# A change to a kernel

A Trainium2 kernel in raw Bass. Each change is traced through the code before it is run; then its result is given, and at the end why.

## The inputs

From the reference program:

~~~python
kernel_name = 'mk_adj_preln_d2_adj_r2_984c3d'
~~~

The reference program's inputs, by name, type and shape:

~~~text
x: float32 [32, 256, 128]
adj: float32 [256, 256]
L0_gnn_W1: float32 [256, 128]
L0_gnn_b1: float32 [256]
L0_gnn_g1: float32 [256]
L0_gnn_be1: float32 [256]
L0_gnn_W2: float32 [128, 256]
L0_gnn_b2: float32 [128]
L0_gnn_g2: float32 [128]
L0_gnn_be2: float32 [128]
L1_gnn_Wg0: float32 [128, 128]
L1_gnn_bg0: float32 [128]
L1_gnn_Wg1: float32 [128, 128]
L1_gnn_bg1: float32 [128]
L1_gnn_Wih: float32 [4, 512, 128]
L1_gnn_Whh: float32 [4, 512, 128]
L1_gnn_bih: float32 [4, 512]
L1_gnn_bhh: float32 [4, 512]
~~~

## The kernel

This version passes the check below. Parts that the changes do not touch are left out, as marked.

~~~python
import concourse.bass as bass
from concourse import mybir
from contextlib import ExitStack
F32 = mybir.dt.float32
F32R = mybir.dt.float32r
ALU = mybir.AluOpType
ACT = mybir.ActivationFunctionType
AX = mybir.AxisListType
P = 128
KIB = 1024
def gnn_lstm_kernel(nc, x, adj, W1, b1, g1, be1, W2, b2, g2, be2,
                    Wg0, bg0, Wg1, bg1, Wih, Whh, bih, bhh, out):
    B, N, D = x.shape
    TT = N // P
    HH = W1.shape[0] // P
    GB = 4
    NG = B // GB
    GC = GB * N
    BANK = 512
    CHUNKS = NG // 2
    CB = 2 * GB
    SKIP = Wih.shape[0]
    GATES = Wih.shape[1] // P
    RG = TT * GB
    EPS = 1e-5
    R_B1, R_G1, R_BE1 = 0, HH, 2 * HH
# ... lines 27 to 29 left out
    R_BG = R_BHH + SKIP * GATES
    ROWS = R_BG + 2
    ctx = ExitStack()
    with ctx:
# ... lines 34 to 41 left out
        NMAT = 2 * SKIP - 1
# ... lines 43 to 46 left out
        z1 = at("z1", [P, HH, NG, GC], F32, AT_Z)
        h_hi = at("h_hi", [P, CHUNKS, CB * N], F32R, AT_Z)
        h_lo = at("h_lo", [P, CHUNKS, CB * N], F32R, AT_Z + 32 * KIB)
        z2 = at("z2", [P, NG, GC], F32, AT_Z2)
        agg_hi = at("agg_hi", [P, 2, GC], F32R, AT_Z2)
        agg_lo = at("agg_lo", [P, 2, GC], F32R, AT_Z2 + 8 * KIB)
# ... lines 53 to 55 left out
        raw_2 = at("raw_2", [P, HH * P], F32, AT_Z2 + 28 * KIB)
        raw_g = at("raw_g", [P, 2, D], F32, AT_Z2 + 29 * KIB)
        raw_v = at("raw_v", [ROWS, D], F32, AT_Z2 + 31 * KIB)
        normed2 = at("normed2", [P, 2, TT, GB, D], F32, AT_Z2)
        w1_hi = at("w1_hi", [P, HH, P], F32R, AT_Z2 + 22 * KIB)
        w1_lo = at("w1_lo", [P, HH, P], F32R, AT_Z2 + 23 * KIB)
        adj_t = at("adj_t", [P, TT, N], F32, AT_Z2 + 24 * KIB)
        mid_hi = at("mid_hi", [P, CHUNKS, BANK], F32R, AT_Z2)
        mid_lo = at("mid_lo", [P, CHUNKS, BANK], F32R, AT_Z2 + 8 * KIB)
        cell = at("cell", [P, CHUNKS, BANK], F32, AT_Z2 + 16 * KIB)
# ... lines 66 to 68 left out
        wl_hi = at("wl_hi", [P, NMAT, GATES, P], F32R, AT_WL)
        wl_lo = at("wl_lo", [P, NMAT, GATES, P], F32R, AT_WL + NMAT * 2 * KIB)
        normed = at("normed", [P, 2, TT, GB, D], F32, AT_Y)
        y_col = at("y_col", [P, 2, GC], F32, AT_Y)
        s_hi = at("s_hi", [P, 2, GC], F32R, AT_S)
        s_lo = at("s_lo", [P, 2, GC], F32R, AT_S + 8 * KIB)
        r_hi = at("r_hi", [P, 2, GC], F32R, AT_R)
        r_lo = at("r_lo", [P, 2, GC], F32R, AT_R + 8 * KIB)
        gate = at("gate", [P, SLOTS, GATES, BANK], F32, AT_Y)
        st1 = at("st1", [P, HH, 2 * NG, 6], F32, AT_R + 15 * KIB)
        st2 = at("st2", [P, 2 * NG, 6], F32, AT_Y)
        w2_t = at("w2_t", [P, HH, P], F32, AT_R + 14 * KIB)
        raw_a = at("raw_a", [P, TT, N], F32, AT_Z + 48 * KIB)
        a_norm = at("a_norm", [P, TT, N], F32, AT_Z + 50 * KIB)
        raw_1 = at("raw_1", [P, HH, D], F32, AT_Z + 52 * KIB)
        ahat_t = at("ahat_t", [P, TT, N], F32, AT_Z + 54 * KIB)
        lnst1 = at("lnst1", [P, CHUNKS, 2 * RG, 6], F32, AT_Z + 60 * KIB)
        lnt1 = at("lnt1", [P, CHUNKS, 6, 2 * RG], F32, AT_Z + 62 * KIB)
        w1_t = at("w1_t", [P, HH, P], F32, AT_Z + 56 * KIB)
        s_t = at("s_t", [P, 2, GC], F32, AT_S)
        agg_t = at("agg_t", [P, 2, GC], F32, AT_Z2)
        raw_l = at("raw_l", [P, NMAT, GATES, D], F32, AT_R)
# ... lines 91 to 95 left out
        ident = sb("ident", [P, P])
# ... lines 97 to 102 left out
        vec = sb("vec", [P, ROWS])
        lbias = sb("lbias", [P, SKIP * GATES])
        mv = sb("mv", [P, 3, 2])
        sc_a = sb("sc_a", [P, 3])
        sh_a = sb("sh_a", [P, 3])
        deg = sb("deg", [P, 5, TT])
        bnt = sb("bnt", [P, 4, HH])
# ... lines 110 to 113 left out
        rstd1 = sb("rstd1", [P, CHUNKS, 2 * RG])
        shift1 = sb("shift1", [P, CHUNKS, 2 * RG])
        rstd = sb("rstd", [P, 2, RG])
        shift = sb("shift", [P, 2, RG])
        ps = ctx.enter_context(nc.psum_tensor("ps", [P, 8, BANK], F32))
        def both(first):
            return ps[:, first:first + 2, :].rearrange("p a c -> p (a c)")
        def sem(name):
            return ctx.enter_context(nc.semaphore(name))
        ld_adj, ld_w1, ld_w, ld_vec, ld_lstm = (sem(n) for n in ("ld_adj", "ld_w1", "ld_w", "ld_vec", "ld_lstm"))
        EARLY = 3
        LOADS = [(0, GB // 2), (GB // 2, GB // 2), (GB, GB)] + [(c * CB, CB) for c in range(1, CHUNKS)]
        ld_x = [sem(f"ld_x{n}") for n in range(len(LOADS))]
        BATCHES = [(g * GB, GB) for g in range(EARLY, 4)] + [(c * CB, CB) for c in range(2, CHUNKS)]
        FIRST_STATS = 2 * EARLY + len(BATCHES)
        FIRST_TILES = NG + EARLY
        FIRST_TAILS = NG - EARLY
        const_ready = sem("const_ready")
        adj_ps, adj_sb = sem("adj_ps"), sem("adj_sb")
        sums_ps = sem("sums_ps")
        scaled, ahat_ps = sem("scaled"), sem("ahat_ps")
        ahat_head, ahat_ready = sem("ahat_head"), sem("ahat_ready")
        w1_ps, w1_head, w1_ready = sem("w1_ps"), sem("w1_head"), sem("w1_ready")
        vec_ps, w2_ps, w2_sb = sem("vec_ps"), sem("w2_ps"), sem("w2_sb")
        early_ps, early_sb = sem("early_ps"), sem("early_sb")
        w1_whole, ahat_whole = sem("w1_whole"), sem("ahat_whole")
        rs_ps = sem("rs_ps")
        rs_read = sem("rs_read")
        whole_bank = sem("whole_bank")
        seeded_1, seeded_2 = sem("seeded_1"), sem("seeded_2")
        ident_ready = sem("ident_ready")
        wl_ps, wl_head, wl_done = sem("wl_ps"), sem("wl_head"), sem("wl_done")
        step = sem("step")
        pstep = sem("pstep")
        var_ready, root_ready = sem("var_ready"), sem("root_ready")
        st_ready, stat_ready = sem("st_ready"), sem("stat_ready")
# ... lines 150 to 155 stand in the diff
        y_ready, y_ps, x1_ready = sem("y_ready"), sem("y_ps"), sem("x1_ready")
        n_ready, n_head, n_tail = sem("n_ready"), sem("n_head"), sem("n_tail")
        agg2_ps, agg2_head, agg2_tail = (sem(n) for n in ("agg2_ps", "agg2_head", "agg2_tail"))
        r_ps, r_head, r_tail = sem("r_ps"), sem("r_head"), sem("r_tail")
        u_ps, u_head, u_tail = sem("u_ps"), sem("u_head"), sem("u_tail")
        h_ps, h_head, h_tail = sem("h_ps"), sem("h_head"), sem("h_tail")
        gates_ps = sem("gates_ps")
        gates_sb = sem("gates_sb")
        c_ready, tc_ready, h_done = sem("c_ready"), sem("tc_ready"), sem("h_done")
        even_ready, odd_ready = sem("even_ready"), sem("odd_ready")
        out_ps, row_ready = sem("out_ps"), sem("row_ready")
        out_done = sem("out_done")
        ACT_TILES = RG // 4
        HB = GB // 2
        def half_rows(v, h):
            return v.rearrange("p (t b) -> p t b", b=GB)[:, :, h * HB:(h + 1) * HB]
        def half_tiles(v, h):
            return v[:, :, h * HB:(h + 1) * HB, :]
        def batch_rows(first, graphs):
            return slice(first % CB // GB * RG, (first % CB + graphs) // GB * RG)
        def half_of_group(v, h):
            return half_tiles(v.rearrange("p (t b d) -> p t b d", t=TT, b=GB), h)
        STEPS = []
        for w in range(1, SKIP + 1):
            windows = N // w
            parts = -(-windows * CB // BANK)
            for part in range(parts):
                first, end = (-(-windows * k // parts) for k in (part, part + 1))
                for s in range(w):
                    STEPS.append((w, s, first, end - first))
# ... lines 186 to 209 left out
        final_unit = (CHUNKS - 1, LAST)
        UNIT, PIECE, ROW_BANK = {}, {}, {}
# ... lines 212 to 232 left out
        def gate_half_at(f, half):
            return GATE_AT[UNIT[final_unit], f] + half * GATES
        def columns(half):
            return slice(half * (BANK // 2), (half + 1) * (BANK // 2))
# ... lines 237 to 240 left out
        def cell_of(c, n):
            w, s, first, count = STEPS[n]
            if w == 1:
                return gate[:, UNIT[c, n] % SLOTS, 0, 0:count * CB]
            return cell[:, c, 0:count * CB]
# ... lines 246 to 256 left out
        def _(sp):
            def load_x(n):
                first, graphs = LOADS[n]
                sp.dma_start(x_row[:, first:first + graphs, :, :],
                             x[first:first + graphs, :, :].rearrange("b (p t) d -> p b t d", t=TT)).then_inc(ld_x[n], 16)
# ... lines 262 to 270 left out
            for w in range(SKIP):
                sp.dma_start(raw_l[:, w, :, :], Wih[w].rearrange("(q p) d -> p q d", p=P)).then_inc(ld_lstm, 16)
            for w in range(1, SKIP):
                sp.dma_start(raw_l[:, SKIP + w - 1, :, :], Whh[w].rearrange("(q p) d -> p q d", p=P)).then_inc(ld_lstm, 16)
            for row, v in ((R_B1, b1), (R_G1, g1), (R_BE1, be1)):
                sp.dma_start(raw_v[row:row + HH, :], v.rearrange("(k p) -> k p", p=P)).then_inc(ld_vec, 16)
            for row, v in ((R_B2, b2), (R_G2, g2), (R_BE2, be2)):
                sp.dma_start(raw_v[row:row + 1, :], v.rearrange("(k p) -> k p", p=P)).then_inc(ld_vec, 16)
            for row, v in ((R_BG, bg0), (R_BG + 1, bg1)):
                sp.dma_start(raw_v[row:row + 1, :], v.rearrange("(k p) -> k p", p=P)).then_inc(ld_vec, 16)
            for row, v in ((R_BIH, bih), (R_BHH, bhh)):
                sp.dma_start(raw_v[row:row + SKIP * GATES, :], v.rearrange("w (q p) -> (w q) p", p=P)).then_inc(ld_vec, 16)
# ... lines 283 to 289 left out
        def _(pool):
            pool.memset(ident[:, :], 0.0).then_inc(const_ready, 1)
# ... lines 292 to 297 left out
            links = {"value": 0}
            def link(instruction):
                links["value"] = links["value"] + 1
                instruction.then_inc(pstep, 1)
                pool.wait_ge(pstep, links["value"])
# ... lines 303 to 333 left out
            for g in range(EARLY):
                c, k = divmod(g, 2)
                rows = slice(k * RG, (k + 1) * RG)
                for h in range(2):
# ... lines 338 to 341 left out
                    link(pool.tensor_tensor(root_, v, minus_half, ALU.pow))
# ... lines 343 to 351 left out
            for n, (first, graphs) in enumerate(BATCHES):
                c, rows = first // CB, batch_rows(first, graphs)
                half_r, v4, less_mean2 = (lnt1[:, c, t, rows] for t in (2, 4, 5))
                pool.wait_ge(st_ready, 2 * EARLY + n + 1)
                link(pool.tensor_tensor(half_r, v4, powers[:, 0:v4.shape[-1]], ALU.pow))
                pool.tensor_tensor(shift1[:, c, rows], less_mean2, half_r, ALU.mult)
                pool.tensor_scalar(rstd1[:, c, rows], half_r, 2.0, None, ALU.mult).then_inc(stat_ready, 1)
                pool.wait_ge(stat_ready, 2 * EARLY + n + 1)
                for g in range(first // GB, (first + graphs) // GB):
                    rows = slice(g % 2 * RG, (g % 2 + 1) * RG)
                    normalise(normed, EARLY + g, g, rstd1[:, c, rows], shift1[:, c, rows], max(0, g - 2 - EARLY + 1))
            root(1, bnt[:, 1, 0:HH], bnt[:, 0, 0:HH])
            root(2, bnt[:, 1, 0:1], bnt[:, 0, 0:1])
            for h in range(2):
# ... lines 366 to 368 left out
                link(pool.tensor_tensor(root_, v, minus_half, ALU.pow))
# ... lines 370 to 376 left out
            for g in range(1, NG):
# ... lines 378 to 381 left out
        def _(pe):
# ... lines 383 to 386 left out
            def aggregate(k, a_hi, a_lo, done, graphs=range(GB)):
                for b in graphs:
                    for m in range(TT):
                        rows = slice((m * GB + b) * D, (m * GB + b + 1) * D)
# ... lines 391 to 393 left out
            def early_aggregate(g):
                k = g % 2
                for h in range(2):
# ... lines 397 to 399 left out
                    for b in range(h * HB, (h + 1) * HB):
                        for m in range(TT):
                            rows = slice((m * GB + b) * D, (m * GB + b + 1) * D)
# ... lines 403 to 405 left out
            def early_product(g):
                for c in range(2):
                    cols = slice(c * BANK, (c + 1) * BANK)
                    pe.wait_ge(early_sb, 2 * g + c + 1)
                    for hh in range(HH):
                        if g:
                            pe.wait_ge(z1_sb, 2 * (g - 1) + hh + 1)
                        last = pe.matmul(ps[:, 4 + 2 * hh + c, :], w1_t[:, hh, :], agg_t[:, g % 2, cols],
                                         start=True, stop=True)
                        if c:
                            last.then_inc(z1_ps, 1)
            def weights_1(g, hh, c):
                cols = slice(c * BANK, (c + 1) * BANK)
                return three(ps[:, 4 + 2 * hh + c, :], w1_hi[:, hh, :], w1_lo[:, hh, :],
                             agg_hi[:, g % 2, cols], agg_lo[:, g % 2, cols], True, True)
            def aggregate_1(g):
                pe.wait_ge(n_tail, g - EARLY + 1)
                if g - 2 < EARLY:
                    pe.wait_ge(early_sb, 2 * (g - 2) + 2)
                else:
                    pe.wait_ge(agg_tail, g - 2 - EARLY + 1)
                aggregate(g % 2, ahat_hi, ahat_lo, agg_ps)
            def first_product(g):
                pe.wait_ge(agg_tail, g - EARLY + 1)
                for hh in range(HH):
                    pe.wait_ge(z1_sb, 2 * (g - 1) + hh + 1)
                    for c in range(2):
                        last = weights_1(g, hh, c)
                    last.then_inc(z1_ps, 1)
            pe.wait_ge(const_ready, 3)
            pe.wait_ge(ld_adj, 16)
            for t in range(TT):
                for n in range(TT):
                    last = pe.matmul(ps[:, 7, t:t + 1], raw_a[:, n, t:N:TT], ones[:, 0:1], start=n == 0, stop=n == TT - 1)
            last.then_inc(sums_ps, 1)
            for m in range(TT):
                for n in range(TT):
                    last = pe.transpose(ps[:, 0, m * N + n * P:m * N + (n + 1) * P],
                                        raw_a[:, n, m:N:TT], ident[:, :])
            last.then_inc(adj_ps, 1)
            pe.wait_ge(scaled, 1)
            for m in range(TT):
                for n in range(TT):
                    last = pe.transpose(ps[:, 4 + m, n * P:(n + 1) * P],
                                        a_norm[:, n, m:N:TT], ident[:, :])
                last.then_inc(ahat_ps, 1)
            pe.wait_ge(ld_w1, 16)
            for k in range(HH):
                last = pe.transpose(ps[:, 6, k * P:(k + 1) * P], raw_1[:, k, :], ident[:, :])
            last.then_inc(w1_ps, 1)
            pe.wait_ge(ahat_whole, TT)
            pe.wait_ge(adj_sb, 1)
            early_aggregate(0)
            pe.wait_ge(w1_whole, 1)
            for g in range(1, EARLY):
                early_product(g - 1)
                early_aggregate(g)
            pe.wait_ge(ahat_ready, 1)
            pe.wait_ge(w1_ready, 1)
            aggregate_1(EARLY)
            early_product(EARLY - 1)
# ... lines 467 to 475 stand in the diff
                last = pe.transpose(ps[:, 6, k * P:(k + 1) * P], raw_2[:, k * P:(k + 1) * P], ident[:, :])
            last.then_inc(w2_ps, 1)
            for m in range(TT):
                last = pe.matmul(ps[:, 7, 0:N], ones[:, :], adj_t[:, m, :], start=m == 0, stop=m == TT - 1)
            last.then_inc(rs_ps, 1)
            def transpose_lstm(first, count):
                for n in range(first, first + count):
                    for q in range(GATES):
                        last = pe.transpose(ps[:, n % 4, q * P:(q + 1) * P], raw_l[:, n, q, :], ident[:, :])
                    last.then_inc(wl_ps, 1)
            pe.wait_ge(ld_lstm, 16 * NMAT)
# ... lines 487 to 507 stand in the diff
                                     start=hh == 0, stop=hh == HH - 1, skip_group_check=True)
                last.then_inc(z2_ps, 1)
            pe.wait_ge(wl_done, 4)
            transpose_lstm(4, NMAT - 4)
            def rows_again(k, bank):
                for t in range(TT):
                    for b in range(GB):
                        last = pe.transpose(ps[:, bank + t, b * D:(b + 1) * D],
                                            y_col[:, k, b * N + t:(b + 1) * N:TT], ident[:, :])
                last.then_inc(y_ps, 1)
            for h in range(2):
                pe.wait_ge(y_ready, h + 1)
                for t in range(TT):
                    for b in range(HB):
                        first = (h * HB + b) * N + t
                        last = pe.transpose(ps[:, 4 + h, (t * HB + b) * D:(t * HB + b + 1) * D],
                                            y_col[:, 0, first:first + N - t:TT], ident[:, :])
                last.then_inc(y_ps, 1)
            pe.wait_ge(y_ready, 3)
            pe.wait_ge(z2_sb, 2 + NG)
# ... lines 528 to 531 left out
            pe.wait_ge(wl_done, NMAT)
# ... lines 533 to 547 left out
            def first_weights(i, k):
                pe.wait_ge(seeded_1, 2 * i + k + 1)
                for c in range(2):
                    pe.wait_ge(agg2_tail, 2 * (2 * i + k) + c + 1)
                    dst = ps[:, 4 + 2 * k + c, :]
                    cols = slice(c * BANK, (c + 1) * BANK)
                    three(dst, wg_hi[:, 0, :], wg_lo[:, 0, :], s_hi[:, k, cols], s_lo[:, k, cols],
                          False, True).then_inc(r_ps, 1)
            def second_weights(i, k, rows_too):
                if rows_too:
                    pe.wait_ge(x1_ready, 2 * i + 5 + k + 1)
                for n in range(GB * TT):
                    if n % 4 == 0:
                        pe.wait_ge(r_tail, 2 * (2 * i + k) + n // 4 + 1)
                    cols = slice(n // TT * N + n % TT, (n // TT + 1) * N, TT)
                    dst = ps[:, 2 * k + n // 4, (n % 4) * P:(n % 4 + 1) * P]
                    pe.matmul(dst, r_hi[:, k, cols], wg_hi[:, 1, :], start=True, stop=False, skip_group_check=True)
                    pe.matmul(dst, r_hi[:, k, cols], wg_lo[:, 1, :], start=False, stop=False, skip_group_check=True)
                    last = pe.matmul(dst, r_lo[:, k, cols], wg_hi[:, 1, :], start=False, stop=True, skip_group_check=True)
                    if n % 4 == 3:
                        last.then_inc(u_ps, 1)
            def second_aggregate(i, k):
                pe.wait_ge(seeded_2, 2 * i + k + 1)
                for b in range(GB):
                    if b % 2 == 0:
                        pe.wait_ge(u_tail, 2 * (2 * i + k) + b // 2 + 1)
                    for m in range(TT):
                        cols = slice(b * N + m * P, b * N + (m + 1) * P)
                        last = three(ps[:, 4 + 2 * k + b // 2, (b % 2) * N:(b % 2 + 1) * N],
                                     s_hi[:, k, cols], s_lo[:, k, cols],
# ... lines 578 to 615 left out
            def last_unit():
                c, n = final_unit
                w, s, first, count = STEPS[n]
# ... lines 619 to 633 left out
            def unit(c, n, within):
                w, s, first, count = STEPS[n]
                u = UNIT[c, n]
                cols = count * CB
                x_hi, x_lo = (seq(t, c, w, s, first, count) for t in (h_hi, h_lo))
                if w == 1:
                    pe.wait_ge(h_tail, 2 + (2 * c + 2 if u < 2 else NG))
                    if u == 1:
                        pe.wait_ge(h_tail, 2 + NG - 1)
# ... lines 643 to 692 left out
        def _(act):
            def normalise(dst, n, i, k, rstd_, shift_, tiles):
                for m in range(RG - tiles, RG):
                    t, b = divmod(m, GB)
                    last = act.activation(dst[:, k, t, b, :], x_row[:, i * CB + (k * GB + b), t, :], ACT.Identity,
                                          bias=shift_[:, m:m + 1], scale=rstd_[:, m:m + 1])
# ... lines 699 to 704 left out
            def rows_head(src, n, k):
                act.wait_ge(n_ready, n + 1)
                act.activation(s_hi[:, k, :], src[:, k, :, :, :].rearrange("p t b d -> p (t b d)"),
                               ACT.Relu).then_inc(n_head, 1)
            def early_rows(g, h):
# ... lines 710 to 714 left out
                for b in range(h * HB, (h + 1) * HB):
                    m = k * RG + GB + b
                    last = act.activation(normed[:, k, 1, b, :], x_row[:, g * GB + b, 1, :], ACT.Identity,
                                          bias=shift1[:, c, m:m + 1], scale=rstd1[:, c, m:m + 1])
                last.then_inc(n_act, 1)
            def early_rows_out(g, h):
# ... lines 721 to 725 left out
                act.activation(half_of_group(s_t[:, k, :], h), half_tiles(normed[:, k, :, :, :], h),
                               ACT.Relu).then_inc(n_head, 1)
            def early_aggregate_out(g, h):
                cols = slice(h * BANK, (h + 1) * BANK)
                act.wait_ge(early_ps, 2 * g + h + 1)
                act.activation(agg_t[:, g % 2, cols], ps[:, 2 * (g % 2) + h, :], ACT.Copy).then_inc(early_sb, 1)
            def aggregate_head(g):
                act.wait_ge(agg_ps, g - EARLY + 1)
                act.activation(agg_hi[:, g % 2, :], both(2 * (g % 2)), ACT.Copy).then_inc(agg_head, 1)
            def hidden(g):
                for hh in range(HH):
                    act.wait_ge(z1_ps, 2 * g + hh + 1)
                    act.activation(z1[:, hh, g, :], both(4 + 2 * hh), ACT.Copy).then_inc(z1_sb, 1)
            def next_rows_1(g):
                c, k = divmod(g, 2)
                batch = [n for n, (first, graphs) in enumerate(BATCHES) if first <= g * GB < first + graphs][0]
                act.wait_ge(stat_ready, 2 * EARLY + batch + 1)
                if g - 2 < EARLY:
                    act.wait_ge(n_head, 2 * (g - 2) + 2)
                else:
                    act.wait_ge(n_tail, g - 2 - EARLY + 1)
                rows = slice(k * RG, (k + 1) * RG)
                normalise(normed, EARLY + g, c, k, rstd1[:, c, rows], shift1[:, c, rows], ACT_TILES)
                if g - 2 < EARLY:
                    act.wait_ge(early_ps, 2 * (g - 2) + 2)
                else:
                    act.wait_ge(agg_ps, g - 2 - EARLY + 1)
                rows_head(normed, EARLY + g, k)
            act.wait_ge(adj_ps, 1)
            for m in range(TT):
                last = act.activation(adj_t[:, m, :].rearrange("p (j s) -> p s j", s=TT),
                                      ps[:, 0, m * N:(m + 1) * N].rearrange("p (s j) -> p s j", s=TT), ACT.Copy)
# ... lines 758 to 760 left out
            act.activation(ahat_t[:, 0, :].rearrange("p (j s) -> p s j", s=TT),
                           ps[:, 4, 0:N].rearrange("p (s j) -> p s j", s=TT), ACT.Identity,
                           scale=dinv[:, 0:1]).then_inc(ahat_whole, 1)
# ... lines 764 to 767 left out
            act.activation(w1_t[:, :, :].rearrange("p k c -> p (k c)"), ps[:, 6, 0:HH * P], ACT.Copy).then_inc(w1_whole, 1)
# ... lines 769 to 775 left out
            act.activation(w1_hi[:, :, :], w1_t[:, :, :], ACT.Copy).then_inc(w1_head, 1)
            act.wait_ge(ahat_whole, TT)
            act.activation(ahat_hi[:, :, :], ahat_t[:, :, :], ACT.Copy).then_inc(ahat_head, 1)
            for g in range(2, EARLY):
                hidden(g - 2)
                for h in range(2):
                    early_rows(g, h)
                    early_aggregate_out(g - 1, h)
                    early_rows_out(g, h)
            hidden(EARLY - 2)
            next_rows_1(EARLY)
            for h in range(2):
                early_aggregate_out(EARLY - 1, h)
            next_rows_1(EARLY + 1)
            for g in range(EARLY, NG):
                aggregate_head(g)
                if g == EARLY:
                    hidden(g - 1)
                if g + 2 < NG:
# ... lines 795 to 811 stand in the diff
            act.activation(z2[:, NG - 1, :], both(6), ACT.Copy).then_inc(z2_sb, 1)
            act.wait_ge(bn2_ready, 1)
            def batchnormed(i, k):
                if i:
                    act.wait_ge(y_ps, 2 * i + k)
                if 2 * i + k == NG - 1:
                    act.wait_ge(z2_sb, 2 + NG)
                act.activation(y_col[:, k, :], z2[:, 2 * i + k, :], ACT.Identity,
                               bias=sh_a[:, 2:3], scale=sc_a[:, 2:3]).then_inc(y_ready, 1)
            def tanh_c(c, n):
                w, s, first, count = STEPS[n]
                u, cols = UNIT[c, n], count * CB
                act.wait_ge(c_ready, u + 1)
                act.activation(gate[:, u % SLOTS, 2, 0:cols], cell_of(c, n), ACT.Tanh).then_inc(tc_ready, 1)
            def last_gates_in(before):
                c, n = final_unit
                u, w = UNIT[c, n], STEPS[n][0]
                act.wait_ge(h_done, u - SLOTS + 1)
                g_ = gate[:, u % SLOTS, :, :]
                def taken(f, half):
                    act.wait_ge(gates_ps, gate_half_at(f, half))
                    col = (w - 1) * GATES + f
                    act.activation(g_[:, f, columns(half)], ps[:, half_bank(f, half), 0:BANK // 2],
                                   ACT.Tanh if f == 2 else ACT.Sigmoid,
                                   bias=lbias[:, col:col + 1]).then_inc(gates_sb, 1)
# ... lines 837 to 851 left out
            def gates_in(c, n, before):
                w, s, first, count = STEPS[n]
                cols, u = count * CB, UNIT[c, n]
                if u >= SLOTS:
                    act.wait_ge(h_done, u - SLOTS + 1)
                for f in gates_of(n):
                    act.wait_ge(gates_ps, GATE_AT[u, f])
                    col = (w - 1) * GATES + f
                    act.activation(gate[:, u % SLOTS, f, 0:cols], ps[:, bank_of(u, f), 0:cols],
                                   ACT.Tanh if f == 2 else ACT.Sigmoid,
                                   bias=lbias[:, col:col + 1]).then_inc(gates_sb, 1)
                    if f == 2 and before:
                        tanh_c(*before)
            def aggregated_head(i, k):
                act.wait_ge(agg2_ps, 2 * i + k + 2)
                for c in range(2):
                    act.activation(s_hi[:, k, c * BANK:(c + 1) * BANK], ps[:, 2 * k + c, :], ACT.Copy).then_inc(agg2_head, 1)
            def first_weights_head(i, k):
                for c in range(2):
                    act.wait_ge(r_ps, 2 * (2 * i + k) + c + 1)
                    act.activation(r_hi[:, k, c * BANK:(c + 1) * BANK], ps[:, 4 + 2 * k + c, :], ACT.Relu).then_inc(r_head, 1)
            def seed(layer, k, done):
                act.activation(both(4 + 2 * k).rearrange("p (b t) -> p b t", b=GB),
                               bias_rows[:, layer, :].unsqueeze(1).broadcast_to((P, GB, N)), ACT.Copy).then_inc(done, 1)
# ... lines 876 to 884 left out
            def second_weights_head(i, k):
                for c in range(2):
                    act.wait_ge(u_ps, 2 * (2 * i + k) + c + 1)
                    act.activation(s_hi[:, k, c * BANK:(c + 1) * BANK], ps[:, 2 * k + c, :], ACT.Copy).then_inc(u_head, 1)
            def layers_head(i, k):
                act.wait_ge(h_ps, 2 * i + k + 1)
                act.activation(of_group(h_hi, i, k), by_node(4 + 2 * k), ACT.Relu).then_inc(h_head, 1)
# ... lines 892 to 916 left out
            for h in range(2):
                cols = slice(h * BANK, (h + 1) * BANK)
                act.activation(y_col[:, 0, cols], z2[:, 0, cols], ACT.Identity,
                               bias=sh_a[:, 2:3], scale=sc_a[:, 2:3]).then_inc(y_ready, 1)
            batchnormed(0, 1)
            for n in range(5, NMAT):
                lstm_head(n, ps[:, n % 4, :])
            for k in range(2):
                batchnormed(1, k)
            for h in range(2):
                act.wait_ge(stat_ready, FIRST_STATS + h + 1)
                for b in range(h * HB, (h + 1) * HB):
                    m = GB + b
                    last = act.activation(normed2[:, 0, 1, b, :], x_row[:, b, 1, :], ACT.Identity,
                                          bias=shift[:, 0, m:m + 1], scale=rstd[:, 0, m:m + 1])
# ... lines 932 to 934 left out
                act.activation(s_hi[:, 0, :].rearrange("p (t b d) -> p t b d", t=TT, b=GB)[:, :, h * HB:(h + 1) * HB, :],
                               half_tiles(normed2[:, 0, :, :, :], h), ACT.Relu).then_inc(n_head, 1)
# ... lines 937 to 959 left out
            for i in range(1, CHUNKS):
                graph_layers(i, i + 1 < CHUNKS, i + 3 < CHUNKS, i == 1)
# ... lines 962 to 972 left out
        def _(dve):
            for s in (z2_sb, h_tail):
                dve.sem_inc(s, 2)
            links = {"value": 0}
            def link(instruction):
                links["value"] = links["value"] + 1
                instruction.then_inc(step, 1)
                dve.wait_ge(step, links["value"])
            def split(head, tail, src):
                link(dve.tensor_copy(head, src))
                return dve.tensor_tensor(tail, src, head.bitcast(F32), ALU.subtract)
            def rows_tail(src, n, k):
                dve.wait_ge(n_head, n + 1)
                dve.scalar_tensor_tensor(out=s_lo[:, k, :], in0=src[:, k, :, :, :].rearrange("p t b d -> p (t b d)"),
                                         scalar=0.0, in1=s_hi[:, k, :].bitcast(F32), op0=ALU.max,
                                         op1=ALU.subtract).then_inc(n_tail, 1)
            def row_stats(i, k):
                for t in range(TT):
                    for b in range(GB):
                        last = dve.bn_stats(lnst[:, k, t * GB + b, :], x_row[:, i * CB + (k * GB + b), t, :])
# ... lines 993 to 1000 stand in the diff
                dve.tensor_scalar(v, var, EPS, None, ALU.add).then_inc(var_ready, 1)
                if n == 1:
                    dve.wait_ge(vec_ps, 1)
                    link(dve.tensor_copy(vec[:, :], ps[:, 5, 0:ROWS]))
                bias, gamma, beta = (vec[:, r:r + width] for r in rows)
                link(dve.tensor_tensor(mu, mean, bias, ALU.add))
                link(dve.tensor_tensor(d, bias, mu, ALU.subtract))
                dve.wait_ge(root_ready, n + 1)
                link(dve.tensor_tensor(scale, root, gamma, ALU.mult))
                if width == 1:
                    dve.scalar_tensor_tensor(out=shift_, in0=d, scalar=scale, in1=beta, op0=ALU.mult,
                                             op1=ALU.add).then_inc(done, 1)
                else:
                    link(dve.tensor_tensor(d, d, scale, ALU.mult))
                    dve.tensor_tensor(shift_, d, beta, ALU.add).then_inc(done, 1)
            def row_tiles(g, graphs):
                ready = [n for n, (first, count) in enumerate(LOADS) if first <= g * GB + graphs[0] < first + count][0]
                dve.wait_ge(ld_x[ready], 16)
                c, k = divmod(g, 2)
                for b in graphs:
                    for t in range(TT):
                        last = dve.bn_stats(lnst1[:, c, k * RG + t * GB + b, :], x_row[:, g * GB + b, t, :])
                return last
            def early_stats(g, h):
                link(row_tiles(g, range(h * HB, (h + 1) * HB)))
            def early_affine(g, h):
                c, k = divmod(g, 2)
                rows = slice(k * RG, (k + 1) * RG)
                for t in range(TT):
                    for b in range(h * HB, (h + 1) * HB):
                        last = dve.bn_aggr(first_mv[:, t * GB + b, :], lnst1[:, c, k * RG + t * GB + b, :])
                link(last)
# ... lines 1033 to 1041 left out
            def batch_stats(n):
                first, graphs = BATCHES[n]
                for g in range(first // GB, (first + graphs) // GB):
                    last = row_tiles(g, range(GB))
                link(last)
                c, rows = first // CB, batch_rows(first, graphs)
# ... lines 1048 to 1052 left out
                link(dve.tensor_tensor(both_, stats[:, :, 2], stats[:, :, 5], ALU.add))
                dve.tensor_tensor(sq, diff, diff, ALU.mult)
                dve.tensor_scalar(less_mean2, mean2, -1.0, None, ALU.mult)
                link(dve.tensor_scalar(v4, both_, 4.0 / D, 4.0 * EPS, ALU.mult, ALU.add))
                dve.tensor_tensor(v4, v4, sq, ALU.add).then_inc(st_ready, 1)
            def aggregate_tail(g):
                dve.wait_ge(agg_head, g - EARLY + 1)
                dve.tensor_tensor(agg_lo[:, g % 2, :], both(2 * (g % 2)), agg_hi[:, g % 2, :].bitcast(F32),
                                  ALU.subtract).then_inc(agg_tail, 1)
            def hidden_stats(g):
                for hh in range(HH):
                    dve.wait_ge(z1_sb, 2 * g + hh + 1)
                    for c in range(2):
                        dve.bn_stats(st1[:, hh, 2 * g + c, :],
                                     z1[:, hh, g, c * BANK:(c + 1) * BANK]).then_inc(step, 1)
                        links["value"] = links["value"] + 1
# ... lines 1069 to 1072 left out
            for t in range(TT):
                last = dve.tensor_tensor(ahat_t[:, t, 0:P], raw_a[:, t, t:N:TT], ident[:, :], ALU.mult)
            link(last)
            link(dve.reduce_sum(diag, ahat_t[:, :, 0:P], axis=AX.X))
            link(dve.scalar_tensor_tensor(out=rest, in0=row, scalar=1.0, in1=diag, op0=ALU.add, op1=ALU.subtract))
# ... lines 1078 to 1082 left out
            for t in range(TT):
                block_ = raw_a[:, t, t:N:TT]
                last = dve.tensor_tensor(block_, block_, ident[:, :], ALU.add)
            link(last)
# ... lines 1087 to 1092 left out
            dve.tensor_scalar(ahat_t[:, 1, :].rearrange("p (j s) -> p s j", s=TT),
                              ps[:, 5, 0:N].rearrange("p (s j) -> p s j", s=TT), dinv[:, 1:2], None,
                              ALU.mult).then_inc(ahat_whole, 1)
            early_affine(0, 1)
            for g, h in [(g, h) for g in range(1, EARLY) for h in range(2)]:
                early_stats(g, h)
                early_affine(g, h)
            batch_stats(0)
            w1_parts()
            hidden_stats(0)
            batch_stats(1)
            hidden_stats(1)
            rows_tail(normed, EARLY + EARLY, EARLY % 2)
            batch_stats(2)
            rows_tail(normed, EARLY + EARLY + 1, (EARLY + 1) % 2)
            for g in range(EARLY, NG):
                aggregate_tail(g)
# ... lines 1110 to 1118 stand in the diff
            for layer in range(2):
                last = dve.tensor_scalar(bias_rows[:, layer, :], ps[:, 7, 0:N], vec[:, R_BG + layer:R_BG + layer + 1], None,
                                         ALU.mult)
            last.then_inc(rs_read, 1)
            dve.tensor_tensor(lbias[:, :], vec[:, R_BIH:R_BIH + SKIP * GATES], vec[:, R_BHH:R_BHH + SKIP * GATES], ALU.add)
            dve.tensor_copy(ident_r[:, :], ident[:, :])
            split(adj_hi[:, :, :], adj_lo[:, :, :], adj_t[:, :, :])
            dve.wait_ge(ld_w, 48)
            split(wg_hi[:, :, :], wg_lo[:, :, :], raw_g[:, :, :])
            def lstm_tail(n, bank):
                dve.wait_ge(wl_head, n + 1)
                dve.tensor_tensor(wl_lo[:, n, :, :].rearrange("p q c -> p (q c)"), bank,
                                  wl_hi[:, n, :, :].rearrange("p q c -> p (q c)").bitcast(F32),
                                  ALU.subtract).then_inc(wl_done, 1)
            def second_out(i, k):
                dve.wait_ge(z2_ps, 2 * i + k + 1)
                dve.tensor_copy(z2[:, 2 * i + k, :], both(4 + 2 * k)).then_inc(z2_sb, 1)
                dve.wait_ge(z2_sb, 2 + 2 * i + k + 1)
                for c in range(2):
                    dve.bn_stats(st2[:, 2 * (2 * i + k) + c, :],
                                 z2[:, 2 * i + k, c * BANK:(c + 1) * BANK]).then_inc(step, 1)
            with dve.Fori(0, CHUNKS - 1) as i:
# ... lines 1141 to 1143 left out
            second_out(CHUNKS - 1, 0)
            lstm_tail(CHUNKS - 1, ps[:, CHUNKS - 1, :])
            for c in range(2):
                dve.wait_ge(z2_ps, NG + c)
                dve.bn_stats(st2[:, 2 * NG - 2 + c, :], ps[:, 6 + c, :]).then_inc(last_stats, 1)
            links["value"] = links["value"] + NG * 2 - 2
            dve.wait_ge(step, links["value"])
            dve.wait_ge(last_stats, 2)
            batchnorm_affine(2, [st2[:, :, :]], HH, 1, (R_B2, R_G2, R_BE2), bn2_ready)
# ... lines 1153 to 1158 left out
            def first_half_group(h):
                dve.wait_ge(y_ps, h + 1)
                rows = x_row[:, h * HB:(h + 1) * HB, :, :].rearrange("p b t d -> p t b d")
                link(dve.tensor_tensor(rows, ps[:, 4 + h, :].rearrange("p (t b d) -> p t b d", t=TT, b=HB), rows, ALU.add))
                tiles = [t * GB + b for t in range(TT) for b in range(h * HB, (h + 1) * HB)]
                for m in tiles:
                    last = dve.bn_stats(lnst[:, 0, m, :], x_row[:, m % GB, m // GB, :])
                last.then_inc(x1_ready, 1)
                dve.wait_ge(x1_ready, h + 1)
                for m in tiles:
                    last = dve.bn_aggr(first_mv[:, m, :], lnst[:, 0, m, :])
                link(last)
# ... lines 1171 to 1183 left out
            def aggregated_tail(i, k):
                for c in range(2):
                    cols = slice(c * BANK, (c + 1) * BANK)
                    dve.wait_ge(agg2_head, 2 * (2 * i + k) + c + 1)
                    dve.tensor_tensor(s_lo[:, k, cols], ps[:, 2 * k + c, :], s_hi[:, k, cols].bitcast(F32),
                                      ALU.subtract).then_inc(agg2_tail, 1)
            def first_weights_tail(i, k):
                for c in range(2):
                    cols = slice(c * BANK, (c + 1) * BANK)
                    dve.wait_ge(r_head, 2 * (2 * i + k) + c + 1)
                    dve.scalar_tensor_tensor(out=r_lo[:, k, cols], in0=ps[:, 4 + 2 * k + c, :], scalar=0.0,
                                             in1=r_hi[:, k, cols].bitcast(F32), op0=ALU.max,
                                             op1=ALU.subtract).then_inc(r_tail, 1)
            def second_weights_tail(i, k):
                for c in range(2):
                    cols = slice(c * BANK, (c + 1) * BANK)
                    dve.wait_ge(u_head, 2 * (2 * i + k) + c + 1)
                    dve.tensor_tensor(s_lo[:, k, cols], ps[:, 2 * k + c, :], s_hi[:, k, cols].bitcast(F32),
# ... lines 1202 to 1259 left out
            def count(instruction):
                links["value"] = links["value"] + 1
                instruction.then_inc(step, 1)
                return links["value"]
            def result(c, n):
                w, s, first, count = STEPS[n]
# ... lines 1266 to 1276 left out
            def h_parts(c, n):
                w, s, first, windows = STEPS[n]
# ... lines 1279 to 1282 left out
            def head_of(c, n, h_there):
                hi, lo, h_ = h_parts(c, n)
                dve.wait_ge(step, h_there)
                return count(dve.tensor_copy(hi, h_))
            def tail_of(c, n, head_there):
                hi, lo, h_ = h_parts(c, n)
                dve.wait_ge(step, head_there)
# ... lines 1290 to 1312 left out
            def last_unit(before):
# ... lines 1314 to 1318 left out
                def new_cell(half, kept):
                    dve.wait_ge(step, kept)
# ... lines 1321 to 1348 left out
            for kind, *which in ORDER:
# ... lines 1350 to 1356 left out
                w, s, first, windows = STEPS[n]
                cols, u = windows * CB, UNIT[c, n]
# ... lines 1359 to 1380 left out
                if s:
                    dve.wait_ge(step, kept_there)
# ... lines 1383 to 1405 left out
~~~

## The check

Each version is built for the chip and then run in the instruction-level simulator with its race detector on. The run must end, and the outputs must be finite and agree with the reference within bounds. A version can fail by a data race, a semaphore race, a deadlock, NaN or inf, wrong values, a read of memory that it has not written, or a refusal by the build. The simulator fills memory that was never written with NaN and refuses most reads of bytes that still belong to an earlier tile.

## Change 1, to the kernel above

~~~diff
--- before.py
+++ after.py
@@ -150,6 +150,7 @@
         n_act = sem("n_act")
         agg_ps, agg_head, agg_tail = (sem(n) for n in ("agg_ps", "agg_head", "agg_tail"))
         z1_ps, z1_sb = sem("z1_ps"), sem("z1_sb")
+        last_ps, last_read = sem("last_ps"), sem("last_read")
         bn1_ready, bn2_ready = sem("bn1_ready"), sem("bn2_ready")
         hid_ready, z2_ps, z2_sb = sem("hid_ready"), sem("z2_ps"), sem("z2_sb")
         last_stats = sem("last_stats")
@@ -467,9 +468,14 @@
             for g in range(EARLY, NG - 1):
                 aggregate_1(g + 1)
                 first_product(g)
-            first_product(NG - 1)
+            pe.wait_ge(agg_tail, NG - EARLY)
+            for hh in range(HH):
+                pe.wait_ge(z1_sb, 2 * (NG - 2) + hh + 1)
+                for c in range(2):
+                    weights_1(NG - 1, hh, c).then_inc(last_ps, 1)
             pe.wait_ge(ld_vec, 16 * 10)
             pe.wait_ge(z1_sb, 2 * NG)
+            pe.wait_ge(last_read, HH * 2)
             pe.transpose(ps[:, 5, 0:ROWS], raw_v[:, :], ident[0:ROWS, 0:ROWS]).then_inc(vec_ps, 1)
             pe.wait_ge(ld_w, 48)
             for k in range(HH):
@@ -487,21 +493,26 @@
             transpose_lstm(0, 4)
             pe.wait_ge(w2_sb, 1)
             pe.wait_ge(rs_read, 1)
-            def second_product(i, k):
+            def second_product(i, k, halves):
                 pe.wait_ge(z2_sb, 2 * i + k + 1)
                 for hh in range(HH):
-                    pe.wait_ge(hid_ready, HH * (2 * i + k) + hh + 1)
+                    if not (halves and hh == 0):
+                        pe.wait_ge(hid_ready, 1 + HH * (2 * i + k) + hh + 1)
                     for c in range(2):
+                        if halves and hh == 0:
+                            pe.wait_ge(hid_ready, c + 1)
                         last = pe.matmul(ps[:, 4 + 2 * k + c, :], w2_t[:, hh, :],
                                          z1[:, hh, 2 * i + k, c * BANK:(c + 1) * BANK],
                                          start=hh == 0, stop=hh == HH - 1, skip_group_check=True)
                 last.then_inc(z2_ps, 1)
-            with pe.Fori(0, CHUNKS - 1) as i:
+            second_product(0, 0, True)
+            second_product(0, 1, False)
+            with pe.Fori(1, CHUNKS - 1) as i:
                 for k in range(2):
-                    second_product(i, k)
-            second_product(CHUNKS - 1, 0)
+                    second_product(i, k, False)
+            second_product(CHUNKS - 1, 0, False)
             pe.wait_ge(z2_sb, NG)
-            pe.wait_ge(hid_ready, HH * NG)
+            pe.wait_ge(hid_ready, 1 + HH * NG)
             for c in range(2):
                 for hh in range(HH):
                     last = pe.matmul(ps[:, 6 + c, :], w2_t[:, hh, :], z1[:, hh, NG - 1, c * BANK:(c + 1) * BANK],
@@ -795,17 +806,26 @@
                     next_rows_1(g + 2)
                 if g > EARLY:
                     hidden(g - 1)
-            hidden(NG - 1)
+            for hh in range(HH):
+                act.wait_ge(last_ps, 2 * hh + 2)
+                act.activation(z1[:, hh, NG - 1, :], both(4 + 2 * hh), ACT.Copy).then_inc(z1_sb, 1)
             def lstm_head(n, bank):
                 act.wait_ge(wl_ps, n + 1)
                 act.activation(wl_hi[:, n, :, :].rearrange("p q c -> p (q c)"), bank, ACT.Copy).then_inc(wl_head, 1)
             act.wait_ge(bn1_ready, 1)
-            with act.Fori(0, CHUNKS) as i:
+            def hidden_relu(g, hh, cols):
+                v = z1[:, hh, g, cols]
+                act.activation(v, v, ACT.Relu, bias=sh_a[:, hh:hh + 1], scale=sc_a[:, hh:hh + 1]).then_inc(hid_ready, 1)
+            for c in range(2):
+                hidden_relu(0, 0, slice(c * BANK, (c + 1) * BANK))
+            hidden_relu(0, 1, slice(0, GC))
+            for hh in range(HH):
+                hidden_relu(1, hh, slice(0, GC))
+            lstm_head(0, ps[:, 0, :])
+            with act.Fori(1, CHUNKS) as i:
                 for k in range(2):
                     for hh in range(HH):
-                        v = z1[:, hh, 2 * i + k, :]
-                        act.activation(v, v, ACT.Relu, bias=sh_a[:, hh:hh + 1],
-                                       scale=sc_a[:, hh:hh + 1]).then_inc(hid_ready, 1)
+                        hidden_relu(2 * i + k, hh, slice(0, GC))
                 lstm_head(i, ps[:, i, :])
             lstm_head(4, ps[:, 0, :])
             act.wait_ge(last_stats, 2)
@@ -993,8 +1013,7 @@
                 last.then_inc(st_ready, 1)
             def batchnorm_affine(n, stats, first, width, rows, done):
                 for k, s in enumerate(stats):
-                    last = dve.bn_aggr(mv[:, first + k, :], s)
-                link(last)
+                    link(dve.bn_aggr(mv[:, first + k, :], s))
                 mean, var = mv[:, first:first + width, 0], mv[:, first:first + width, 1]
                 v, root, mu, d = (bnt[:, t, 0:width] for t in range(4))
                 scale, shift_ = sc_a[:, first:first + width], sh_a[:, first:first + width]
@@ -1110,9 +1129,15 @@
                 if g + 2 < NG:
                     rows_tail(normed, EARLY + g + 2, g % 2)
                 hidden_stats(g - 1)
-            hidden_stats(NG - 1)
-            dve.wait_ge(step, links["value"])
-            batchnorm_affine(1, [st1[:, hh, :, :] for hh in range(HH)], 0, HH, (R_B1, R_G1, R_BE1), bn1_ready)
+            for hh in range(HH):
+                for c in range(2):
+                    dve.wait_ge(last_ps, 2 * hh + c + 1)
+                    last = dve.bn_stats(st1[:, hh, 2 * NG - 2 + c, :], ps[:, 4 + 2 * hh + c, :]).then_inc(last_read, 1)
+                dve.wait_ge(step, links["value"])
+                dve.wait_ge(last_read, 2 * hh + 2)
+                last = dve.bn_aggr(mv[:, hh, :], st1[:, hh, :, :])
+            link(last)
+            batchnorm_affine(1, [], 0, HH, (R_B1, R_G1, R_BE1), bn1_ready)
             dve.wait_ge(w2_ps, 1)
             dve.tensor_copy(w2_t[:, :, :], ps[:, 6, 0:HH * P].rearrange("p (k c) -> p k c", k=HH)).then_inc(w2_sb, 1)
             dve.wait_ge(rs_ps, 1)
~~~

### Trace

1. The hunks in order.
- Semaphores: `last_ps` and `last_read` are added.
- PE, last first product: `first_product(NG - 1)` is unrolled. It keeps the `agg_tail` and `z1_sb` waits and raises `last_ps` once per bank (4, 5, 6, 7). A wait on `last_read` for `HH * 2` precedes the transpose into bank 5.
- PE, second product: `halves` is added, `hid_ready` numbers move up by one, group pair 0 is peeled, and the loop starts at 1.
- ACT: the last `hidden` waits on `last_ps`. The ReLU of group 0, hh 0 is split in two, chunk 0 is peeled, and the loop starts at 1.
- DVE, `batchnorm_affine`: `link` moves inside the loop over `stats`.
- DVE, tail: the last group's `bn_stats` reads PSUM instead of `z1`, and `bn_aggr` moves out to the caller.

2. Sizes. HH = 2, since the code has `HH = W1.shape[0] // P` and W1 is [256, 128]; so PE uses banks `4 + 2 * hh + c` up to 7. `GC` is two banks, so 1024 columns. NG is 2·CHUNKS; NG = 8 and CHUNKS = 4 are used below as trial values.

3. PE's last product. `last_ps` reaches 1, 2, 3, 4 after banks 4, 5, 6, 7. Before bank 4 PE waits `z1_sb` ≥ 2·6+1 = 13, and before banks 6 and 7 it waits 14. These are the values that `first_product(7)` used, so the earlier ACT copies of both bank pairs have ended. DVE has no earlier reads of these banks in this loop, because `hidden_stats` reads `z1`. Overwriting is therefore ordered.

4. The hid_ready numbers. ACT gives 1 and 2 for the halves of (0, hh 0), 3 for (0, 1), 4 and 5 for group 1, and for g the values 1+2g+hh+1. PE waits 1 and 2 by `c + 1`, then 1+0+1+1 = 3 for hh 1. Group 1 waits 4 and 5; group 2 (i = 1) waits 6 and 7; group 6 waits 14 and 15. The final wait, `1 + HH * NG` = 17, equals ACT's total of 2+1+2+12 = 17. Each half's `c` columns match the half that ACT wrote.

5. Loop trips. PE covers groups 0 and 1, then 2 to 5 in the loop over i = 1, 2, then 6, then 7. ACT covers 0 and 1, then 2 to 7. `lstm_head(0)` is peeled and the loop gives 1 to 3, so `wl_head` keeps its order for DVE's `lstm_tail`. DVE's loop still runs from 0 and matches by `z2_ps`.

6. Does DVE's statistics path read finished values? For hh 0 it waits `last_ps` 1 and 2 and writes st1 slots 14 and 15. `wait_ge(step, links["value"])` covers slots 0 to 13, and `wait_ge(last_read, 2 * hh + 2)` covers the last two. `bn_aggr` for hh 0 carries no increment, and `link(last)` is on hh 1's. The old loop also linked only its last `bn_aggr`; the Trainium skill does not state completion order across DVE instructions in that form. Several DVE waits lie between the two here, among them the one for the hh 1 `bn_stats`, which were issued after the first `bn_aggr`. `batchnorm_affine(1, [], ...)` never touches a missing `last`, and n = 2 links its single statistic.

7. Is the last `z1` copy finished before the ReLU reads it on ACT? DVE no longer waits for `z1_sb` of group 7. However, `batchnorm_affine` with n = 1 does `dve.wait_ge(vec_ps, 1)`, and PE raises `vec_ps` only after `pe.wait_ge(z1_sb, 2 * NG)`. So `bn1_ready` still comes after every `z1` copy, transitively. DVE's reads of `z1` groups 0 to 6 end before `bn1_ready` through the `step` wait.

8. Deadlock? `last_read` for PE needs only DVE's four `bn_stats`, which need `last_ps`; `last_ps` needs `agg_tail` and `z1_sb` 14. DVE's loop trip at g = 7 needs `z1_sb` for group 6, given by ACT's `hidden(6)`. None of these depends on the transposes after `last_read`, so no cycle exists.

9. Reuse of banks 4 to 7 after the product. The transpose into bank 5 and `raw_2` into bank 6 come after `z1_sb` 16 and `last_read` 4, so both readers are done. Second product (0, 0) writes banks 4 and 5 after `w2_sb` and `rs_read`, which are later on DVE than the copy of `vec` out of bank 5.

10. Two readers of one bank. ACT does `act.wait_ge(last_ps, 2 * hh + 2)` and then reads `both(4 + 2 * hh)`, banks 4 and 5 for hh 0. DVE does `dve.wait_ge(last_ps, 2 * hh + c + 1)` and reads `ps[:, 4 + 2 * hh + c, :]`, banks 4 then 5, on all partitions. At `last_ps` = 2 ACT starts on banks 4 and 5, while DVE may still be in bank 4 and is only then allowed into bank 5. Is there an edge between them? ACT waits neither on `last_read` nor on any DVE count here, and DVE no longer waits on `z1_sb` for group 7. Nothing printed orders them.

11. Does read against read matter? The Trainium skill's PSUM page says that two engines on one bank and quadrant at once raise `PSUM_COLLISION`, ScalarE-read with VectorE-read included, and that colliding readers mostly get wrong data. Elsewhere the printed kernel separates such readers. `aggregate_tail` waits `agg_head`, and `lstm_tail` waits `wl_head`. In the twin of this code ACT does `act.wait_ge(last_stats, 2)` before `both(6)`, after DVE's `bn_stats` of banks 6 and 7. The new tail lacks that edge. The same holds for banks 6 and 7 at `last_ps` = 4.

12. Operand legality. `bn_stats` of a 512-wide fp32 PSUM bank already appears for `st2`, and `last_read` and `last_ps` each have one incrementing engine. No space changes apart from two semaphores.

13. Weighing. Counts, loops, statistics and `z1` ordering close. The one open place is ACT's copy and DVE's `bn_stats` reading the same banks unordered, released by the same `last_ps` value, so an overlap in bank 5 is likely. The forecast is a PSUM bank conflict reported as a race; the doubt is whether the detector counts two reads.

Verdict before the run: it fails with a data race (chance of passing: 36 in 100).

### Result

The version failed with a data race.

~~~text
PsumBankConflict: PSUM bank conflict (core 0): Activation READ(ps) and the earlier DVE READ(ps) both use PSUM bank 4, partitions 0-31, and nothing orders them: the earlier instruction is DVE instruction #173 and engine Activation is only synchronized with DVE instructions through #168.
Prior Instruction I-4779 : DVE BNStats wait:S[last_ps]>=1 out=[dt.float32@st1_82_set+84:[[192, 128], [1, 6]]] in=[dt.float32@ps_set+2048:[[4096, 128], [1, 512]]]  update:S[last_read]++1
Current Instruction I-3525 : ACT Activation wait:S[last_ps]>=2 out=[dt.float32@z1_50_set+7168:[[16384, 128], [1, 1024]]] in=[dt.float32@ps_set+2048:[[4096, 128], [1, 1024]], 0, 1, 0] func=ActivationFunctionType.Copy  update:S[z1_sb]++1
~~~

## Trying a fix

Step 10 found this: the prior DVE `BNStats` of bank 4 (`last_ps` 1) and the current Activation copy of banks 4 and 5 (`last_ps` 2) lack an edge. ACT's copies must follow `last_read` 2 and 4, which also covers banks 6 and 7.

~~~diff
--- before.py
+++ after.py
@@ -809,4 +809,5 @@
             for hh in range(HH):
                 act.wait_ge(last_ps, 2 * hh + 2)
+                act.wait_ge(last_read, 2 * hh + 2)
                 act.activation(z1[:, hh, NG - 1, :], both(4 + 2 * hh), ACT.Copy).then_inc(z1_sb, 1)
             def lstm_head(n, bank):
~~~

ACT now starts each copy after DVE's two reads of that bank pair, so neither pair has two readers at once. DVE's four reads need only `last_ps` and precede its `vec_ps` wait, so no cycle forms. Increment 3 of `last_read` follows DVE's own wait for 2, so the count is sound. The remaining risk is a hidden fault in the peeled loops or the first `bn_aggr`, which carries no increment; a pass is likely. Chance of passing: 87 in 100.

The patched version passed the check.

The run confirms that ACT's wait on `last_read` cures the conflict; the patched version was not run on a chip. It gives up any overlap of ACT's copy of a bank pair with DVE's reads of that same pair; the copy of banks 4 and 5 may still run beside DVE's reads of banks 6 and 7. The forecast's "need only `last_ps`" is false: the hh 1 reads also follow DVE's `step` and `last_read` waits. The cause's "must" is too strong: DVE waiting on `z1_sb` first would order the readers too.

## Why change 1 failed

The message names the two unordered reads of bank 4, and the Trainium skill's PSUM page gives the rule: ScalarE-read overlapping VectorE-read on one bank and quadrant raises `PSUM_COLLISION`, and colliding readers mostly get wrong data. Before the change DVE read `z1` after `z1_sb`, so only ACT read these banks here. A chip would be harmed if the reads overlap; not run.

The trace in hindsight. The forecast was right. Step 10 decided it: ACT "waits neither on `last_read` nor on any DVE count here", which the message confirms. Step 11 supplied the rule and the twin wait `last_stats`. The message bears out the trial sizes of step 2: `z1` offset 7168 is 7·1024 and its row 16384 is 2·8·1024, so NG = 8 and HH = 2. `st1` offset 84 is 14·6, the slot 14 of step 6. Step 13 left open whether two reads count; they do, and the pair named is in bank 4, met before the bank 5 overlap it expected. The banks 6 and 7 case that step 11 also raised is ordered in the patched version by the same wait at hh = 1. Step 6 is wrong to find no guidance for the first `bn_aggr`: the VectorE page treats a same-engine read after a write, and reports that a semaphore or one intervening DVE instruction removes the stale read it measured. Here DVE's `bn_stats` of hh 1 and the `link` on the second `bn_aggr` both lie before the first reader of that result.

To carry over. When a statistics read moves from the SBUF copy to the PSUM bank it came from, check that the copying engine and the new reader are ordered with each other; one producer count that releases both does not order them with each other, and reads by two engines of one bank and quadrant collide when they overlap.
